# A change to a kernel

A Trainium2 kernel in Tile. Each change is traced through the code before it is run; then its result is given, and at the end why.

## The inputs

From the reference program:

~~~python
kernel_name = 'mk_hybrid_d1_jaxref_r4_f88e99'
~~~

The reference program's inputs, by name, type and shape:

~~~text
L0_attn_a_x: float32 [8, 1024, 256]
L0_attn_a_ln_w: float32 [256]
L0_attn_a_ln_b: float32 [256]
L0_attn_a_Wq: float32 [256, 256]
L0_attn_a_Wk: float32 [256, 256]
L0_attn_a_Wv: float32 [256, 512]
L0_attn_a_Wg: float32 [256, 512]
L0_attn_a_g_norm_w: float32 [128]
L0_attn_a_Wo: float32 [512, 256]
L0_attn_b_wq: float32 [256, 256]
L0_attn_b_bq: float32 [256]
L0_attn_b_wk: float32 [256, 256]
L0_attn_b_bk: float32 [256]
L0_attn_b_wv: float32 [256, 256]
L0_attn_b_bv: float32 [256]
L0_attn_b_wo: float32 [256, 256]
L0_attn_b_bo: float32 [256]
L0_attn_b_rel_bias: float32 [32, 16]
L0_ffn_W_r: float32 [256, 256]
L0_ffn_W_k: float32 [256, 256]
L0_ffn_W_v: float32 [256, 256]
L0_ffn_mu_r: float32 [256]
L0_ffn_mu_k: float32 [256]
~~~

## The kernel

This version passes the check below. Parts that the changes do not touch are left out, as marked.

~~~python
# ... lines 1 to 5 stand in the diff
from concourse import mybir
from concourse._compat import with_exitstack
F32 = mybir.dt.float32
F32R = mybir.dt.float32r
BF16 = mybir.dt.bfloat16
AF = mybir.ActivationFunctionType
ALU = mybir.AluOpType
AX = mybir.AxisListType
PSUM = bass.MemoryType.PSUM
DRAM = bass.MemoryType.DRAM
P = 128
B, T, D = 8, 1024, 256
NT = T // P
ND = D // P
HALF = 512
EPS = 1e-5
RH, RDK, RDV = 4, 64, 128
AH, AHD = 16, 16
# ... lines 24 to 49 stand in the diff
    ("ident", P), ("cos", NT * 32), ("sin", NT * 32), ("dec", 2 * RH), ("gc", RH // 2),
):
    _C[_name] = (_at, _at + _n)
    _at += _n
NCONST = _at
def constants():
    f = np.float32
    c = np.zeros((P, NCONST), f)
    def put(name, a):
        c[:, _C[name][0] : _C[name][1]] = a.reshape(P, -1)
    put("ident", np.eye(P, dtype=f))
    i = np.arange(P)
    inv = f(1.0) / f(10000.0) ** (np.arange(0, RDK, 2, dtype=f) / f(RDK))
    freqs = (np.arange(T, dtype=f)[:, None] * inv[None, :]).astype(f).astype(np.float64)
    tok = lambda a: a.astype(f).reshape(NT, P, 32).transpose(1, 0, 2)
    put("cos", tok(np.cos(freqs)))
    put("sin", tok(np.sin(freqs)))
    gamma = 1.0 - 2.0 ** (-5.0 - np.arange(RH))
    dec = np.concatenate(
# ... lines 69 to 71 left out
    put("dec", dec.astype(f))
    gc = np.zeros((P, RH // 2), f)
    for pr in range(RH // 2):
        gc[:RDK, pr] = gamma[2 * pr] ** P
        gc[RDK:, pr] = gamma[2 * pr + 1] ** P
    put("gc", gc)
    stat = np.zeros((2, NSTAT, T), f)
# ... lines 79 to 93 stand in the diff
        np.log(np.maximum(n, 1).astype(f) / f(half)) / f(np.log(MAXDIST / half)) * f(NBUCK - half)
    ).astype(np.int32)
    bucket = np.maximum(np.where(n < half, n, np.minimum(large, NBUCK - 1)), 0)
    assert (bucket[n >= P] == NBUCK - 1).all()
# ... lines 98 to 104 stand in the diff
    for k in ("Wq", "Wk", "Wv", "Wg", "Wo"):
        out["a_" + k] = a["L0_attn_a_" + k]
    chan = lambda v: v.reshape(ND, P).T
    out["a_ln"] = np.stack([chan(a["L0_attn_a_ln_w"]), chan(a["L0_attn_a_ln_b"])], axis=1)
    out["a_gn"] = a["L0_attn_a_g_norm_w"].reshape(P, 1)
    for k in ("W_r", "W_k", "W_v"):
        out["f_" + k] = a["L0_ffn_" + k].T
    out["f_mu"] = np.stack([chan(a["L0_ffn_mu_r"]), chan(a["L0_ffn_mu_k"])], axis=1)
    for k in ("wq", "wk", "wv", "wo"):
        out["b_" + k] = a["L0_attn_b_" + k].T
    out["b_bqk"] = np.stack([chan(a["L0_attn_b_bq"]), chan(a["L0_attn_b_bk"])], axis=1)
    out["b_bv"] = chan(a["L0_attn_b_bv"])
    out["b_bo"] = a["L0_attn_b_bo"].reshape(1, D)
    out["b_rel"] = a["L0_attn_b_rel_bias"]
    out.update(constants())
    return {k: np.ascontiguousarray(v) for k, v in out.items()}
@with_exitstack
def layer_kernel(ctx: ExitStack, tc: tile.TileContext, ap: dict, out: bass.AP):
    nc = tc.nc
    x = ap["x"]
    nc.scalar.add_instruction(
        mybir.InstLoadActFuncSet(
            name=nc.get_next_instruction_name(), act_func_set_id=0, ins=[], outs=[],
            engine=mybir.EngineType.Activation,
        )
    )
    cpool = ctx.enter_context(tc.tile_pool(name="const", bufs=1))
    work = ctx.enter_context(tc.tile_pool(name="work", bufs=2))
    psum = ctx.enter_context(tc.tile_pool(name="psum", bufs=2, space=PSUM))
# ... lines 134 to 164 stand in the diff
        return cm[:, _C[name][0] : _C[name][1]]
    ident = part("ident")
    cos = part("cos").rearrange("p (n d) -> p n d", n=NT)
    sin = part("sin").rearrange("p (n d) -> p n d", n=NT)
    dec, gc = part("dec"), part("gc")
    ln = const([P, 2, ND], "ln")
    nc.scalar.dma_start(ln, ap["a_ln"])
    halves = lambda shape, name: [const(shape, f"{name}{i}", F32R) for i in range(2)]
# ... lines 173 to 179 stand in the diff
            nc.scalar.copy(w[0][:, c], t)
            nc.vector.tensor_tensor(w[1][:, c], t, w[0][:, c], ALU.subtract)
    split(wqk, ("a_Wq", "a_Wk"))
    wo_a = const([P, RH, D], "wo_a")
    gn = const([P, 1], "gn")
# ... lines 185 to 187 left out
    mhalf = const([P, NT], "mhalf")
    nc.vector.memset(mhalf, -0.5)
    pms = [const([P, NT, 2, 4], f"pm{i}") for i in range(2)]
    for t in pms:
        nc.vector.memset(t, -3.0e38)
    vst = [const([P, 2, AH, VW], f"vst{i}") for i in range(1)]
    for t in vst:
# ... lines 195 to 209 stand in the diff
    wo_b = const([P, ND, D], "wo_b")
    bqk = const([P, 2, ND], "bqk")
    bo = const([2, D], "bo", F32R)
    ones = const([2, P], "ones", F32R)
    def next_ones():
        split(wv_a, ("a_Wv",))
        split(wg_a, ("a_Wg",))
        nc.scalar.dma_start(wo_a, ap["a_Wo"].rearrange("(h p) n -> p h n", p=P))
        nc.scalar.dma_start(gn, ap["a_gn"])
    def scale_out():
# ... lines 220 to 232 stand in the diff
            nc.vector.scalar_tensor_tensor(w[1], t, by, w[0], ALU.mult, ALU.subtract)
# ... lines 234 to 298 stand in the diff
        y = small([P, n], name + "_y", 4)
        nc.gpsimd.tensor_tensor(y, a, mhalf[:, :n], ALU.pow)
        t = small([P, n], name + "_t", 1)
        nc.gpsimd.tensor_tensor(t, y, y, ALU.mult)
        nc.gpsimd.tensor_tensor(t, t, a, ALU.mult)
        nc.gpsimd.tensor_scalar(t, t, -0.5, 1.5, ALU.mult, ALU.add)
        nc.gpsimd.tensor_tensor(y, y, t, ALU.mult)
        return y
    def rstd(var, n, scale, eps, name):
        a = small([P, n], name + "_a", 1)
        nc.gpsimd.tensor_scalar(a, var, scale, eps, ALU.mult, ALU.add)
        return power(a, n, name)
    def moments(xc, name):
        st = small([P, 2, 6], name + "_st", 1)
        mv = small([P, 2, 2], name + "_mv", 4)
# ... lines 314 to 317 left out
        nc.gpsimd.tensor_scalar(less, less, -1.0, 0.0, ALU.mult, ALU.add)
# ... lines 319 to 322 left out
    def turned(src, ps):
        p4 = ps.rearrange("p (c n t) -> p c n t", c=ND, n=2)
        for i in range(2):
            for c in range(ND):
                turn(p4[:, c, i, :], src[:, i, c * P : (c + 1) * P])
        return ps.rearrange("p (c t) -> p c t", c=ND)
    def product(a, b, name):
        m = small([P, 2], name, 4)
        nc.gpsimd.tensor_tensor(m, a, b, ALU.mult)
        return m
    def normed(xc, mv, rs, name):
        z = small([P, 2, D], "z", 2)
# ... lines 335 to 340 left out
    def rows_in(ap2, c):
        return ap2[c * CT : (c + 1) * CT, :].rearrange("(n p) d -> p n d", p=P)
    xc = {}
    def retention(b):
        norms = {}
        def prepare(c):
            t = tile2k("xc", 4).rearrange("p (n d) -> p n d", n=2)
# ... lines 348 to 350 left out
            a = small([P, 4], "a_a", 1)
            nc.gpsimd.tensor_scalar(a[:, 2:4], mv[:, :, 1], 1.0 + EPS, EPS * EPS, ALU.mult, ALU.add)
            nc.gpsimd.tensor_scalar(a[:, 0:2], mv[:, :, 1], 1.0, EPS, ALU.mult, ALU.add)
            rs = power(a, 4, "a")
            rs1, rz = rs[:, 0:2], rs[:, 2:4]
            s1, m1 = small([P, 2], "a_s1", 4), product(mv[:, :, 0], rs1, "a_m1")
            nc.gpsimd.tensor_scalar(s1, rs1, 1.0, 1.0, ALU.mult, ALU.add)
            norms[c] = mv, rz, s1, m1
        def turn_chunk(c):
# ... lines 360 to 366 left out
            ps = turned(z, misc("ntp"))
# ... lines 368 to 378 left out
        def project(n, w, name):
            ps = misc(name)
# ... lines 381 to 384 left out
        def queries_keys(n):
            qps = project(n, wqk, "qps")
# ... lines 387 to 400 left out
        def values(n):
            vps = project(n, wv_a, "vps")
# ... lines 403 to 406 left out
        def gates(n):
            gps = project(n, wg_a, "gps")
# ... lines 409 to 412 left out
        def turn_gated(n):
            gtp = misc("gtp")
# ... lines 415 to 419 left out
        def output(n, gT):
            wps = misc("wps")
# ... lines 422 to 427 left out
        def turned_heads(n):
            ta = tas[n]
            tps = misc("tps").rearrange("p (k t) -> p k t", k=4)
            for k in range(4):
                turn(tps[:, k, :], ta[:, k * P : (k + 1) * P])
            qb = qblks[n % 2]
            for hh in range(2):
                r = slice(hh * RDK, (hh + 1) * RDK)
                nc.scalar.copy(qb[r, :, hh, :], tps[r, 0:2, :])
            kT = small([P, 2, P], "kT", 2)
            nc.scalar.copy(kT, tps[:, 2:4, :])
            return qb, kT
        def scores(qb, kT):
            aps = misc("aps")
            for pr in range(2):
                mm(aps[:, pr * 256 : (pr + 1) * 256], kT[:, pr, :],
                   qb[:, pr].rearrange("p h t -> p (h t)"))
            at = tile2k("at")
            nc.scalar.copy(at, aps)
            a3 = at.rearrange("p (h t) -> p h t", h=RH)
            nc.gpsimd.affine_select(
                out=a3, in_=a3, pattern=[[0, RH], [1, P]], compare_op=ALU.is_ge, fill=0.0,
                base=0, channel_multiplier=-1,
            )
            return at
        def attend(n, qb, at, S):
            vs, gs = vss[n], gss[n]
            ops = misc("ops")
            for h in range(RH):
                o = ops[:, h * RDV : (h + 1) * RDV]
                if S is not None:
                    mm(o, qb[:, h // 2, h % 2, :], S[:, h // 2, :], True, False)
                mm(o, at[:, h * P : (h + 1) * P], vs[:, h * RDV : (h + 1) * RDV], S is None, True)
            ss = small([P, RH], "ss")
            junk = small([P, RDV], "junk", 1)
            for h in range(RH):
                nc.scalar.activation(
                    junk, ops[:, h * RDV : (h + 1) * RDV], AF.Square, accum_out=ss[:, h : h + 1]
                )
            nc.vector.tensor_tensor(gs, gs, ops, ALU.mult)
            ra = small([P, RH], "ao_a", 1)
            nc.vector.scalar_tensor_tensor(
                ra, ss, 1.0 / RDV, dec[:, RH : 2 * RH], ALU.mult, ALU.add
# ... lines 471 to 473 left out
            swift(b == 0).tensor_tensor(g3, g3, rr.unsqueeze(2).to_broadcast([P, RH, RDV]), ALU.mult)
        def state(n, S):
            ta, vs = tas[n], vss[n]
            sps = misc("sps")[:, : RH // 2 * RDV].rearrange("p (r v) -> p r v", v=RDV)
            for pr in range(2):
                for hh in range(2):
                    h = 2 * pr + hh
                    mm(sps[hh * RDK : (hh + 1) * RDK, pr],
                       ta[:, 256 + h * RDK : 256 + (h + 1) * RDK], vs[:, h * RDV : (h + 1) * RDV])
            S2 = small([P, RH // 2, RDV], "S", 2)
            if S is None:
                nc.vector.tensor_copy(S2, sps)
            else:
                nc.vector.tensor_tensor(S2, S, sps, ALU.add)
            for pr in range(RH // 2):
                nc.scalar.activation(S2[:, pr], S2[:, pr], AF.Copy, scale=gc[:, pr : pr + 1])
# ... lines 490 to 562 stand in the diff
            nc.gpsimd.memset(zT[:, :, 0:1], 0.0)
        else:
            nc.gpsimd.tensor_copy(zT[:, :, 0:1], lasts[name, b, ch - 1])
        nc.scalar.copy(zT[:, :, 1 : CT + 1], ps)
        prev, cur = zT[:, :, 0:CT], zT[:, :, 1 : CT + 1]
        xk = work.tile([P, ND, CT], F32, tag="xk" + own, name="xk", bufs=1)
        xr = work.tile([P, ND, CT], F32, tag="xr" + own, name="xr", bufs=1)
        eng.tensor_tensor(xk, cur, prev, ALU.subtract)
        for i, t in ((0, xr), (1, xk)):
            for c in range(ND):
# ... lines 573 to 586 stand in the diff
                for c in range(ND):
                    mm(ps[:, i * D : (i + 1) * D], src[:, c, i * P : (i + 1) * P], w[:, c],
                       c == 0, c == ND - 1)
            return ps
# ... lines 591 to 606 stand in the diff
        d = stk[s][b % 2, p]
# ... lines 608 to 626 stand in the diff
                    for c in range(ND):
# ... lines 628 to 635 stand in the diff
                for blk in range(2):
# ... lines 637 to 649 stand in the diff
                    mm3(vps[:, i * D : (i + 1) * D], [t[:, c, i * P : (i + 1) * P] for t in hT],
                        [t[:, c] for t in wb["wv"]], c == 0, c == ND - 1)
            vs = vst[0]
            nc.scalar.copy(
                vs[:, :, :, 0:AHD], vps.rearrange("p (n h d) -> p n h d", n=2, d=AHD)
            )
            for i in range(2):
                nc.sync.dma_start(
# ... lines 658 to 672 stand in the diff
            t, bass.AP(tensor=ud.tensor, offset=ud.offset + 2 * j * NU,
                       ap=[[1, P], [NU, 2], [1, 2 * P]]),
        )
        return t
    def maxima(b, j):
# ... lines 678 to 732 stand in the diff
        hank = [near_bias(2 * g + i, "hk2", 3) for i in range(2)]
        alone = b == B - 1 and g == NG - 1
        for hf in (1, 0):
            def near_of(kt):
                return [qr for qr in (NT - 2 - kt, NT - 1 - kt) if qr >= 0 and qr // 4 == hf]
            kts = sorted(range(NT), key=lambda kt: (not near_of(kt), kt))
            far = sum(not near_of(kt) for kt in kts)
            kts = [kt for n in range(NT) for kt in (kts[n : n + 1] + kts[NT - far + n : NT - far + n + 1])]
# ... lines 741 to 786 stand in the diff
            ri = small([P, 4, 4], "ri")
            nc.vector.reciprocal(ri, t4[:, :, :, AHD])
            on = work.tile([P, 4, 4 * AHD], F32, tag="on", name="on", bufs=1)
            nc.vector.tensor_tensor(
                on.rearrange("p n (h d) -> p n h d", d=AHD),
                t4[:, :, :, 0:AHD], ri.unsqueeze(3).to_broadcast([P, 4, 4, AHD]), ALU.mult,
            )
# ... lines 794 to 800 stand in the diff
            done.add(("w", b))
# ... lines 802 to 817 stand in the diff
                for k in range(ND):
                    mm(bps[:, i * D : (i + 1) * D], oT[:, k, i * P : (i + 1) * P], wo_b[:, k],
# ... lines 820 to 826 stand in the diff
    def lane(make):
        for b in range(B):
# ... lines 829 to 909 stand in the diff
        for k, v in arrays.items()
# ... lines 911 to 916 stand in the diff
~~~

## The check

Each version is built for the chip and then run in the instruction-level simulator with its race detector on. The run must end, and the outputs must be finite and agree with the reference within bounds. A version can fail by a data race, a semaphore race, a deadlock, NaN or inf, wrong values, a read of memory that it has not written, or a refusal by the build. The simulator fills memory that was never written with NaN and refuses most reads of bytes that still belong to an earlier tile. Tile gives a tile its slot at its first write; tiles of one tag take their slots in the order in which the code first writes them, while other ready work may be reordered; a deadlock over slots is found when the kernel is built.

## Change 1, to the kernel above

~~~diff
--- before.py
+++ after.py
@@ -1,5 +1,4 @@
 from contextlib import ExitStack
-import ml_dtypes
 import numpy as np
 import concourse.bass as bass
 import concourse.tile as tile
@@ -24,26 +23,31 @@
 NG = 4
 NPAIR = AH // 2
 NBUCK, MAXDIST = 32, 128
-Q_PARTS, K_PARTS = (0, 0, 1, 1, 0, 2), (0, 1, 0, 1, 2, 0)
+Q_PARTS, K_PARTS = (0, 0, 1), (0, 1, 0)
+NPART = 2
+HROWS = 64
 N_STEP = NT - 2
 NC, CT = 4, 2 * P
 VW = AHD + 1
-LEAD = 2
-NP1, NS2, NM = 2, 3, 2
-NH = 10
-BESIDE, PACE = 7.7, 32
-SUB = 2
-LP, LQ = 3.0, 6.0
-LF = 12.0
-EXTRA = 8
-LASTB, LASTG = 10.0, 5
+NJ = 5
+NE = 5
+LEAD = 40
+OTHERS = 1330.0
+START = 20.0
+SHARE = 1.08
 LATER = 1
-START = 100.0
-ROW_SHIFT = 6 * AHD
+RETAIN = 1.2
+ROW_SHIFT = 3 * AHD
 ROW_STEP = ROW_SHIFT + 2
-NSTAT = P - ROW_SHIFT
-assert ROW_STEP + 3 * N_STEP <= P
+NSTAT = HROWS - ROW_SHIFT
+assert ROW_STEP + NPART * N_STEP <= HROWS
 NU = 3 * P - 1
+HOLD = {
+    "s": 2.2, "p": 2.4, "qps": 3.6, "vps": 3.2, "gps": 3.4, "gtp": 1.6, "wps": 1.8, "tps": 2.2,
+    "aps": 2.0, "ops": 4.2, "sps": 1.4, "ntp": 2.6, "ftp": 1.6, "kps": 2.0, "rps": 2.0, "yps": 2.1,
+    "btp": 2.3, "qkp": 3.0, "bvp": 2.6, "obt": 1.6, "bop": 2.0, "otp": 1.8, "mxp": 1.2,
+    "ups": 1.5, "bps": 1.5,
+}
 _C = {}
 _at = 0
 for _name, _n in (
@@ -79,15 +83,15 @@
     blk = np.arange(T) // P
     stat[1, 0:2] = 1.0
     for s in range(N_STEP):
-        for part in range(3):
-            r = 2 + 3 * s + part
+        for part in range(NPART):
+            r = 2 + NPART * s + part
             stat[0, r] = (blk >= s + 2)[::-1]
             stat[1, r] = blk == s
-    far = np.zeros((NSTAT, 4), f)
-    far[0:2, 3] = 1.0
+    far = np.zeros((NSTAT, NPART + 1), f)
+    far[0:2, NPART] = 1.0
     for s in range(N_STEP):
-        for part in range(3):
-            far[2 + 3 * s + part, part] = 1.0
+        for part in range(NPART):
+            far[2 + NPART * s + part, part] = 1.0
     n = (NU - 1 - np.arange(NU)) - (P - 1)
     half = NBUCK // 2
     large = half + (
@@ -98,7 +102,7 @@
     hot = np.zeros((NBUCK, NU), f)
     hot[bucket, np.arange(NU)] += 1.0
     hot[0] -= 1.0
-    return {"c_main": c, "c_stat": stat.astype(ml_dtypes.bfloat16), "c_far": far, "c_hot": hot}
+    return {"c_main": c, "c_stat": stat, "c_far": far, "c_hot": hot}
 def laid_out(inp):
     a = {k: np.asarray(v) for k, v in inp.items()}
     out = {"x": a["L0_attn_a_x"]}
@@ -134,31 +138,43 @@
     dram = ctx.enter_context(tc.tile_pool(name="dram", bufs=1, space=DRAM))
     def const(shape, name, dt=F32):
         return cpool.tile(shape, dt, tag=name, name=name)
-    def bank(tag, name, bufs):
-        return psum.tile([P, HALF], F32, tag=tag, name=name, bufs=bufs)
+    def tile2k(tag, bufs=1, dt=F32):
+        return work.tile([P, HALF], dt, tag=tag, name=tag, bufs=bufs)
+    banks = psum.tile([P, 7, HALF], F32, tag="banks", name="banks", bufs=1)
+    until = [0.0] * 7
+    clock = [0.0]
+    def lend(name, n):
+        best = None
+        for b in range(7) if n == 1 else (0, 2, 4):
+            at = max(clock[0], *until[b : b + n]) if n == 2 else max(clock[0], until[b])
+            mate = 0.0 if n == 2 or b == 6 else max(0.0, 0.5 - 0.1 * max(0.0, until[b ^ 1] - at))
+            if best is None or (at + mate, at) < best[:2]:
+                best = (at + mate, at, b)
+        _, at, b = best
+        clock[0] = at
+        until[b : b + n] = [at + HOLD[name]] * n
+        return b
+    def room(n):
+        if n == 1:
+            return min(until)
+        return min(max(until[b], until[b + 1]) for b in (0, 2, 4))
     def misc(name):
-        return bank("m", name, NM)
-    order = mybir.DependencyInfo(mybir.DependencyClass.NoSync, mybir.DependencyReason.DATA)
-    queue = {"lane": None}
-    marks = []
-    def on_pe(ins):
-        lane = queue["lane"]
-        if lane is not None:
-            if queue.get(lane) is not None:
-                tc.add_manual_dep(ins.ins if hasattr(ins, "ins") else ins, queue[lane], order, reason="lane")
-            if len(marks) > PACE:
-                tc.add_manual_dep(ins.ins if hasattr(ins, "ins") else ins, marks[-1 - PACE], order, reason="pace")
-            queue[lane] = (ins.ins if hasattr(ins, "ins") else ins).name
-        else:
-            queue["main"] = (ins.ins if hasattr(ins, "ins") else ins).name
-        return ins
-    def mm(o, lhsT, rhs, start=True, stop=True):
-        on_pe(nc.tensor.matmul(o, lhsT, rhs, start=start, stop=stop))
+        return banks[:, lend(name, 1), :]
+    def pair(name):
+        b = lend(name, 2)
+        return banks[:, b : b + 2, :]
+    def mm(o, lhsT, rhs, start=True, stop=True, share=1.0):
+        nc.tensor.matmul(o, lhsT, rhs, start=start, stop=stop)
+        n = 1
+        for d in rhs.shape[1:]:
+            n *= d
+        clock[0] += share * (0.005 + (4 if rhs.dtype == F32 else 1) * max(n, 64) / 2400.0)
     def mm3(o, lhsT, rhs, first, last):
         for n, (i, j) in enumerate(((1, 0), (0, 1), (0, 0))):
             mm(o, lhsT[i], rhs[j], first and n == 0, last and n == 2)
     def turn(o, i):
-        on_pe(nc.tensor.transpose(o, i, ident))
+        nc.tensor.transpose(o, i, ident)
+        clock[0] += 0.11
     cm = const([P, NCONST], "cm")
     nc.scalar.dma_start(cm, ap["c_main"])
     def part(name):
@@ -173,7 +189,7 @@
     wqk, wv_a, wg_a = (halves([P, ND, 2 * D], n) for n in ("wqk", "wv_a", "wg_a"))
     def split(w, names):
         for c in range(ND):
-            t = work.tile([P, HALF], F32, tag="e", name="wt", bufs=4)
+            t = tile2k(f"xo{c % 2}", 2)
             for s, k in enumerate(names):
                 n = 2 * D // len(names)
                 nc.scalar.dma_start(t[:, s * n : (s + 1) * n], ap[k][c * P : (c + 1) * P])
@@ -195,15 +211,13 @@
         nc.gpsimd.memset(t[:, :, :, AHD:VW], 1.0)
     acc = psum.tile([P, HALF], F32, tag="acc", name="acc", bufs=1)
     nc.vector.memset(acc, 0.0)
-    stk = [dram.tile([2, P // AHD, AH, AHD, T], BF16, name=f"stk{i}", tag=f"stk{i}") for i in range(2)]
+    stk = [dram.tile([2, HROWS // AHD, AH, AHD, T], F32, name=f"stk{i}", tag=f"stk{i}") for i in range(2)]
     vd = [dram.tile([NG, NT, P, 4 * VW], F32, name=f"vd{i}", tag=f"vd{i}") for i in range(2)]
     xd = [dram.tile([T, D], F32, name=f"xd{i}", tag=f"xd{i}") for i in range(B)]
     od = [dram.tile([NT, P, D], F32, name=f"od{i}", tag=f"od{i}") for i in range(B)]
     ud = dram.tile([AH, NU], F32, name="ud", tag="ud")
     def small(shape, name, bufs=2, dt=F32):
         return work.tile(shape, dt, tag=name, name=name, bufs=bufs)
-    def tile2k(tag, bufs=1, dt=F32):
-        return work.tile([P, HALF], dt, tag=tag, name=tag, bufs=bufs)
     mu = const([P, 2, ND], "mu")
     wf = {k: const([P, ND, D], k) for k in ("W_r", "W_k", "W_v")}
     wb = {k: halves([P, ND, D], "b" + k) for k in ("wq", "wk", "wv")}
@@ -220,13 +234,13 @@
         nc.vector.tensor_scalar(wo_a, wo_a, gn, 0.5, ALU.mult, ALU.mult)
     def later():
         while ("q", 0, LATER) not in done:
-            yield 0
+            yield None
         nc.sync.dma_start(mu, ap["f_mu"])
         for k, t in wf.items():
             nc.sync.dma_start(t, ap["f_" + k].rearrange("(c p) n -> p c n", p=P))
         nc.vector.tensor_scalar(wf["W_v"], wf["W_v"], 0.5, None, ALU.mult)
         for k, w in wb.items():
-            t = work.tile([P, ND, D], F32, tag="e", name="wt", bufs=4)
+            t = tile2k("xo0", 2).rearrange("p (c n) -> p c n", c=ND)
             nc.sync.dma_start(t, ap["b_" + k].rearrange("(c p) n -> p c n", p=P))
             by = AHD**-0.5 if k == "wq" else 1.0
             nc.scalar.activation(w[0], t, AF.Copy, scale=by)
@@ -234,65 +248,65 @@
         nc.sync.dma_start(wo_b, ap["b_wo"].rearrange("(c p) n -> p c n", p=P))
         nc.sync.dma_start(bqk, ap["b_bqk"])
         nc.vector.tensor_scalar(bqk[:, 0, :], bqk[:, 0, :], AHD**-0.5, None, ALU.mult)
-        yield 0.1
+        yield 3.0
         rel = small([NBUCK, AH], "rel", 1)
         nc.sync.dma_start(rel, ap["b_rel"])
-        hot = tile2k("e", 4)
+        hot = tile2k("xo1", 2)
         nc.sync.dma_start(hot[:NBUCK, :NU], ap["c_hot"])
         ups = misc("ups")
         mm(ups[:AH, :NU], rel, hot[:NBUCK, :NU])
-        usb = tile2k("e", 4)
+        usb = tile2k("xo1", 2)
         nc.vector.tensor_copy(usb[:AH, :NU], ups[:AH, :NU])
         nc.sync.dma_start(ud, usb[:AH, :NU])
-        yield 2
-        bv, bo1 = small([P, ND], "bv", 1), tile2k("e", 4)[0:1, :D]
+        yield 3.0
+        bv, bo1 = small([P, ND], "bv", 1), tile2k("ob0")[0:1, :D]
         nc.sync.dma_start(bv, ap["b_bv"])
         nc.sync.dma_start(bo1, ap["b_bo"])
         bps = misc("bps")
         for c in range(ND):
             mm(bps[0:1, :D], bv[:, c : c + 1], wo_b[:, c], c == 0, c == ND - 1)
         nc.vector.tensor_tensor(bo1, bo1, bps[0:1, :D], ALU.add)
-        bos = [tile2k("e", 4, F32R)[0:1, :D] for _ in range(2)]
-        one = tile2k("e", 4)[0:2, :P]
+        bos = [tile2k("xo1", 2, F32R)[0:1, :D] for _ in range(2)]
+        one = tile2k("ob1")[0:2, :P]
         nc.vector.memset(one, 1.0)
         nc.vector.tensor_copy(ones, one)
         nc.vector.tensor_copy(bos[0], bo1)
         nc.vector.tensor_tensor(bos[1], bo1, bos[0], ALU.subtract)
-        both = tile2k("e", 4)[0:2, :D]
+        both = tile2k("xo0", 2)[0:2, :D]
         for i in range(2):
             nc.sync.dma_start(both[i : i + 1], bos[i].bitcast(F32))
         nc.vector.tensor_copy(bo, both)
-        yield 4
+        yield 1.0
         c_stat = ap["c_stat"]
         for i in range(2):
-            for r in range(ROW_SHIFT, P, AHD):
-                nc.sync.dma_start(
-                    stk[0][i, r // AHD],
-                    bass.AP(tensor=c_stat.tensor, offset=c_stat.offset + (r - ROW_SHIFT) * T,
-                            ap=[[0, AH], [T, AHD], [1, T]]),
-                )
-        stat = work.tile([P, T], BF16, tag="k", name="stat", bufs=NH)
+            nc.sync.dma_start(
+                stk[0][i, ROW_SHIFT // AHD],
+                bass.AP(tensor=c_stat.tensor, offset=c_stat.offset, ap=[[0, AH], [T, AHD], [1, T]]),
+            )
+        stat = work.tile([P, T], F32, tag="k", name="stat", bufs=NJ)
         nc.sync.dma_start(stat[:NSTAT], c_stat[1])
-        far = small([NSTAT, 4], "far", 1)
+        far = small([NSTAT, NPART + 1], "far", 1)
         nc.sync.dma_start(far, ap["c_far"])
         d31, d0 = small([NSTAT, AH], "d31", 1), small([NSTAT, AH], "d0", 1)
         nc.sync.dma_start(d31, ap["b_rel"][NBUCK - 1].partition_broadcast(NSTAT))
         nc.sync.dma_start(d0, ap["b_rel"][0].partition_broadcast(NSTAT))
         nc.vector.tensor_tensor(d31, d31, d0, ALU.subtract)
         fac = small([NSTAT, AH], "fac", 1)
-        nc.vector.tensor_scalar(fac, d31, 0.0, far[:, 3:4], ALU.mult, ALU.add)
-        for part in range(3):
-            db = small([NSTAT, AH], f"db{part}", 1, BF16)
+        nc.vector.tensor_scalar(fac, d31, 0.0, far[:, NPART : NPART + 1], ALU.mult, ALU.add)
+        for part in range(NPART):
+            db = small([NSTAT, AH], f"db{part}", 1, F32R)
             nc.vector.tensor_copy(db, d31)
-            nc.vector.tensor_tensor(d31, d31, db, ALU.subtract)
-            nc.vector.scalar_tensor_tensor(fac, db, far[:, part : part + 1], fac, ALU.mult, ALU.add)
+            nc.vector.tensor_tensor(d31, d31, db.bitcast(F32), ALU.subtract)
+            nc.vector.scalar_tensor_tensor(
+                fac, db.bitcast(F32), far[:, part : part + 1], fac, ALU.mult, ALU.add
+            )
         for h in range(AH):
-            kr = work.tile([P, T], BF16, tag="k", name="kr", bufs=NH)[:NSTAT]
+            kr = work.tile([P, T], F32, tag="k", name="kr", bufs=NJ)[:NSTAT]
             nc.vector.tensor_scalar(kr, stat[:NSTAT], fac[:, h : h + 1], None, ALU.mult)
             for i in range(2):
-                nc.sync.dma_start(stk[1][i, ROW_SHIFT // AHD :, h], kr)
+                nc.sync.dma_start(stk[1][i, ROW_SHIFT // AHD, h], kr)
             if h % 4 == 3:
-                yield 0.1
+                yield 0.0
     def swift(alone):
         return nc.vector if alone else nc.gpsimd
     def power(a, n, name):
@@ -490,73 +504,73 @@
             return S2
         S, gT = None, None
         while len(xc) >= 4:
-            yield 0
+            yield None
         prepare(0)
-        yield 0.1
+        yield 7.0
         nTs[0] = turn_chunk(0)
-        yield 2
+        yield RETAIN
         queries_keys(0)
         if b == 0:
             next_ones()
-        yield 6
+        yield RETAIN
         values(0)
         while len(xc) >= 4:
-            yield 0
+            yield None
         prepare(1)
-        yield 6
+        yield RETAIN
         qb, kT = turned_heads(0)
-        yield 2
+        yield RETAIN
         gates(0)
         if b == 0:
             scale_out()
-        yield 6
+        yield RETAIN
         at = scores(qb, kT)
-        yield 4
+        yield RETAIN
         for n in range(NT):
             more = n + 1 < NT
             if more:
                 queries_keys(n + 1)
                 done.add(("q", b, n + 1))
-                yield 6
+                yield RETAIN
             if n > 0:
                 gT = turn_gated(n - 1)
-                yield 2
+                yield RETAIN
             if more:
                 values(n + 1)
-                yield 6
+                yield RETAIN
             attend(n, qb, at, S)
-            yield 8
+            yield RETAIN
             if more:
                 S = state(n, S)
-                yield 4
+                yield RETAIN
             if n > 0:
                 output(n - 1, gT)
-                yield 8
+                yield RETAIN
             if more:
                 qb, kT = turned_heads(n + 1)
-                yield 2
+                yield RETAIN
                 gates(n + 1)
-                yield 6
+                yield RETAIN
                 if n % 2 == 0 and n + 2 < NT:
                     nTs[n // 2 + 1] = turn_chunk(n // 2 + 1)
                     if n // 2 + 2 < NC:
                         while len(xc) >= 4:
-                            yield 0
+                            yield None
                         prepare(n // 2 + 2)
-                    yield 2
+                    yield RETAIN
                 at = scores(qb, kT)
-                yield 4
+                yield RETAIN
         gT = turn_gated(NT - 1)
-        yield 2
+        yield RETAIN
         output(NT - 1, gT)
-        yield 8
+        yield RETAIN
     lasts = {}
     def ffn_chunk(xt, b, ch, name, own):
         eng = swift(name == "f" and b == 0 or name == "g" and b == B - 1)
         mv, rs = stats(xt, name)
-        yield 0.1
+        yield 7.0
         while ch > 0 and (name, b, ch - 1) not in lasts:
-            yield 0
+            yield None
         ps = turned(normed(xt, mv, rs, name), misc("ftp"))
         zT = work.tile([P, ND, CT + 1], F32, tag="zT" + own, name="zT", bufs=1)
         if ch == 0:
@@ -573,14 +587,14 @@
                 nc.vector.scalar_tensor_tensor(t[:, c], xk[:, c], mu[:, i, c : c + 1], prev[:, c], ALU.mult, ALU.add)
         lasts[name, b, ch] = small([P, ND, 1], name + "_last")
         nc.gpsimd.tensor_copy(lasts[name, b, ch], zT[:, :, CT : CT + 1])
-        yield 2
+        yield 5.0
         kps = misc("kps").rearrange("p (d t) -> p d t", d=ND)
         for d in range(ND):
             for c in range(ND):
                 mm(kps[:, d], wf["W_k"][:, c, d * P : (d + 1) * P], xk[:, c], c == 0, c == ND - 1)
         nc.scalar.activation(xk, kps, AF.Relu)
         eng.tensor_tensor(xk, xk, xk, ALU.mult)
-        yield 8
+        yield 0.8
         def to_tokens(src, w, name):
             ps = misc(name)
             for i in range(2):
@@ -591,16 +605,16 @@
         rps = to_tokens(xr, wf["W_r"], "rps")
         er = xr.rearrange("p c t -> p (c t)")
         nc.scalar.activation(er, rps, AF.Tanh, scale=0.5)
-        yield 8
+        yield 1.8
         yps = to_tokens(xk, wf["W_v"], "yps")
         nc.vector.scalar_tensor_tensor(er, er, 1.0, yps, ALU.add, ALU.mult)
         xf = xt.rearrange("p n d -> p (n d)")
         eng.tensor_tensor(xf, xf, er, ALU.add)
-        yield 8
+        yield 2.5
     def ffn_front(b):
         for c in range(NC):
             while ("r", b, c) not in done:
-                yield 0
+                yield None
             yield from ffn_chunk(xc[b, c], b, c, "f", "f")
             done.add(("f", b, c))
     def rows_of(s, b, t0, p):
@@ -608,19 +622,19 @@
         return bass.AP(tensor=d.tensor, offset=d.offset + t0, ap=[[T, P], [P * T, 2], [1, CT]])
     def project_b(b):
         while b >= 2 and (("w", b - 2) not in done or ("p", b - 2) not in done):
-            yield 0
+            yield None
         for ch in range(NC):
             while ("f", b, ch) not in done:
-                yield 0
+                yield None
             mv, rs = stats(xc[b, ch], "b")
-            yield 0.1
+            yield 7.0
             xt = xc.pop((b, ch))
             ps = turned(normed(xt, mv, rs, "b"), misc("btp"))
             nc.sync.dma_start(rows_in(xd[b], ch), xt)
             hT = [work.tile([P, ND, CT], F32R, tag=f"hT{i}", name="hT", bufs=1) for i in range(2)]
             nc.scalar.copy(hT[0], ps)
             nc.vector.tensor_tensor(hT[1], ps, hT[0], ALU.subtract)
-            yield 2
+            yield 2.2
             for s, w in ((0, "wq"), (1, "wk")):
                 ps = misc("qkp").rearrange("p (k t) -> p k t", k=2)
                 for blk in range(2):
@@ -628,8 +642,8 @@
                         mm3(ps[:, blk], [t[:, c, blk * P : (blk + 1) * P] for t in wb[w]],
                             [t[:, c] for t in hT], c == 0, c == ND - 1)
                 pt = [
-                    work.tile([P, 2, CT], BF16, tag=f"qk{i}", name=f"qk{i}", bufs=2)
-                    for i in range(3)
+                    work.tile([P, 2, CT], F32R, tag=f"qk{i}", name=f"qk{i}", bufs=2)
+                    for i in range(NPART)
                 ]
                 res = work.tile([P, 2, CT], F32, tag="res", name="res", bufs=1)
                 step = slice(None, None, -1) if s == 0 else slice(None)
@@ -637,13 +651,11 @@
                     bias = bqk[:, s, blk : blk + 1]
                     nc.scalar.activation(res[:, blk, step], ps[:, blk], AF.Identity, bias=bias)
                 nc.scalar.copy(pt[0], res)
-                swift(b == 0).tensor_tensor(res, res, pt[0], ALU.subtract)
-                swift(b == 0).tensor_scalar(pt[1], res, 1.0, 0.0, ALU.mult, ALU.add)
-                swift(b == 0).tensor_tensor(pt[2], res, pt[1], ALU.subtract)
+                swift(b == 0).tensor_tensor(pt[1], res, pt[0], ALU.subtract)
                 t0 = (NC - 1 - ch if s == 0 else ch) * CT
                 for p, i in enumerate((Q_PARTS, K_PARTS)[s]):
-                    nc.sync.dma_start(rows_of(s, b, t0, p), pt[i])
-                yield 6
+                    nc.sync.dma_start(rows_of(s, b, t0, p), pt[i].bitcast(F32))
+                yield 0.3
             vps = misc("bvp")
             for i in range(2):
                 for c in range(ND):
@@ -658,15 +670,23 @@
                     vd[b % 2][:, 2 * ch + i].rearrange("g p w -> p g w"),
                     vs[:, i].rearrange("p (g h) d -> p g (h d)", g=NG),
                 )
-            yield 6
+            yield 0.3
         done.add(("j", b))
     stacks = {}
-    def load_head(b, h):
-        q = work.tile([P, T], BF16, tag="q", name="q", bufs=NH)
-        k = work.tile([P, T], BF16, tag="k", name="k", bufs=NH)
-        for s, t in ((0, q), (1, k)):
-            nc.sync.dma_start(t, stk[s][b % 2, :, h])
-        stacks[b, h] = (q, k)
+    def load_pair(b, j):
+        q = work.tile([P, T], F32R, tag="q", name="q", bufs=NJ)
+        k = work.tile([P, T], F32R, tag="k", name="k", bufs=NJ)
+        for hh in range(2):
+            for s, t in ((1, k), (0, q)):
+                nc.sync.dma_start(
+                    t[hh * HROWS : (hh + 1) * HROWS, :].bitcast(F32), stk[s][b % 2, :, 2 * j + hh]
+                )
+        stacks[b, j] = (q, k)
+    def two(ps, q, k, qc, kc, queries):
+        for hh in range(2):
+            r = slice(hh * HROWS, (hh + 1) * HROWS)
+            a, m = (k[r, kc], q[r, qc]) if not queries else (q[r, qc], k[r, kc])
+            mm(ps[:, hh, :], a, m, share=0.5)
     def near_bias(j, tag, bufs):
         t = work.tile([P, 2, 2 * P], F32, tag=tag, name=tag, bufs=bufs)
         nc.sync.dma_start(
@@ -678,55 +698,56 @@
         pm = pms[j % 2]
         hank = near_bias(j, "hk1", 2)
         junk = work.tile([P, 2 * P], BF16, tag="jmax", name="jmax", bufs=1)
+        q, k = stacks[b, j]
         for qr in range(NT):
             qb = NT - 1 - qr
             for hf in range(2):
-                for hh in range(2):
-                    q, k = stacks[b, 2 * j + hh]
-                    t = bank("p1", "p1", NP1)
-                    mm(t, q[:, qr * P : (qr + 1) * P], k[:, hf * HALF : (hf + 1) * HALF])
-                    near = [kb for kb in (qb - 1, qb) if kb >= 0 and kb // 4 == hf]
-                    base = 2 * hf
-                    if near:
-                        c0, c1 = (near[0] % 4) * P, (near[-1] % 4 + 1) * P
-                        h0 = (near[0] - qb + 1) * P
+                t = pair("p")
+                two(t, q, k, slice(qr * P, (qr + 1) * P), slice(hf * HALF, (hf + 1) * HALF), True)
+                near = [kb for kb in (qb - 1, qb) if kb >= 0 and kb // 4 == hf]
+                base = 2 * hf
+                rest = t
+                if near:
+                    c0, c1 = (near[0] % 4) * P, (near[-1] % 4 + 1) * P
+                    h0 = (near[0] - qb + 1) * P
+                    for hh in range(2):
                         nc.vector.tensor_tensor_reduce(
-                            out=junk[:, : c1 - c0], in0=t[:, c0:c1],
+                            out=junk[:, : c1 - c0], in0=t[:, hh, c0:c1],
                             in1=hank[:, hh, h0 : h0 + c1 - c0],
                             scale=1.0, scalar=-3.0e38, op0=ALU.add, op1=ALU.max,
                             accum_out=pm[:, qr, hh, base : base + 1],
                         )
-                        if c0 == 0:
-                            rest = t[:, c1:]
-                        elif c1 == HALF:
-                            rest = t[:, :c0]
-                        else:
-                            rest = t.rearrange("p (a w) -> p a w", w=P)[:, 0:4:3, :]
-                        nc.vector.tensor_reduce(
-                            pm[:, qr, hh, base + 1 : base + 2], rest,
-                            AX.X if len(rest.shape) == 2 else AX.XY, ALU.max,
-                        )
+                    base += 1
+                    if c0 == 0:
+                        rest = t[:, :, c1:]
+                    elif c1 == HALF:
+                        rest = t[:, :, :c0]
                     else:
-                        nc.vector.tensor_reduce(pm[:, qr, hh, base : base + 1], t, AX.X, ALU.max)
-                    yield
+                        rest = t.rearrange("p h (a w) -> p h a w", w=P)[:, :, 0:4:3, :]
+                nc.vector.tensor_reduce(
+                    pm[:, qr, :, base], rest, AX.X if len(rest.shape) == 3 else AX.XY, ALU.max
+                )
+                yield
+    def shift(b, j):
+        pm = pms[j % 2]
         mx = small([P, 2, NT], "mx")
         nc.vector.tensor_reduce(
             mx.rearrange("p h n -> p n h"), pm, AX.X, ALU.max, negate=True
         )
-        ps = bank("p1", "mxp", NP1)
-        on_pe(nc.tensor.transpose(ps[: 2 * NT, :P], mx.rearrange("p h n -> p (h n)"), ident))
-        mr = small([2 * NT, 2, P], "mr", 2, BF16)
+        ps = misc("mxp")
+        turn(ps[: 2 * NT, :P], mx.rearrange("p h n -> p (h n)"))
+        mr = small([2 * NT, 2, P], "mr", 2, F32R)
         nc.scalar.copy(mr[:, 0, :], ps[: 2 * NT, :P])
         nc.vector.tensor_tensor(mr[:, 1, :], ps[: 2 * NT, :P], mr[:, 0, :], ALU.subtract)
-        md = dram.tile([2, NT, 2, P], BF16, name="md", tag="md", bufs=3)
-        nc.sync.dma_start(md.rearrange("h n s t -> (h n) s t"), mr)
+        md = dram.tile([2, NT, 2, P], F32, name="md", tag="md", bufs=3)
+        nc.sync.dma_start(md.rearrange("h n s t -> (h n) s t"), mr.bitcast(F32))
+        q, _ = stacks[b, j]
         for hh in range(2):
-            q, _ = stacks[b, 2 * j + hh]
+            r = hh * HROWS + ROW_SHIFT
             nc.sync.dma_start(
-                q[ROW_SHIFT : ROW_SHIFT + 2, :].rearrange("s (n t) -> s n t", n=NT),
+                q[r : r + 2, :].bitcast(F32).rearrange("s (n t) -> s n t", n=NT),
                 md[hh].rearrange("n s t -> s n t"),
             )
-        yield
     def weigh(b, g):
         va = work.tile([P, NT, 4 * VW], F32, tag="va", name="va", bufs=2)
         nc.sync.dma_start(va, vd[b % 2][g].rearrange("n p w -> p n w"))
@@ -741,46 +762,52 @@
             kts = list(dict.fromkeys(kts))
             turns = [kts, [kts[n ^ 1] for n in range(NT)]]
             def values(n, es):
-                for j, e in enumerate(es):
-                    kt = turns[j % 2][n]
-                    mm(acc[32 * j : 32 * j + VW, :], va[:, kt, j * VW : (j + 1) * VW], e,
-                       n == 0, n == NT - 1)
+                for j in range(4):
+                    kt = turns[j // 2][n]
+                    mm(acc[32 * j : 32 * j + VW, :], va[:, kt, j * VW : (j + 1) * VW],
+                       es[j // 2][:, j % 2, :], n == 0, n == NT - 1, share=0.28)
             last = None
             for n in range(NT):
                 es = []
-                for jj in range(4):
-                    kt = turns[jj % 2][n]
+                for pr in range(2):
+                    kt = turns[pr][n]
                     near = near_of(kt)
-                    q, k = stacks[b, 4 * g + jj]
-                    ps = bank("s2", "s2", NS2)
-                    mm(ps, k[:, kt * P : (kt + 1) * P], q[:, hf * HALF : (hf + 1) * HALF])
-                    e = work.tile([P, HALF], F32, tag="e", name="e", bufs=4)
+                    q, k = stacks[b, 2 * g + pr]
+                    ps = pair("s")
+                    two(ps, q, k, slice(hf * HALF, (hf + 1) * HALF), slice(kt * P, (kt + 1) * P), False)
+                    e = work.tile([P, 2, HALF], F32, tag="e2", name="e2", bufs=NE)
                     if near:
                         c0, c1 = (near[0] % 4) * P, (near[-1] % 4 + 1) * P
                         h0 = (near[0] - (NT - 2 - kt)) * P
-                        u = hank[jj // 2][:, jj % 2, h0 : h0 + c1 - c0]
+                        u = hank[pr][:, :, h0 : h0 + c1 - c0]
+                        part = e[:, :, c0:c1]
                         if alone:
-                            nc.vector.tensor_tensor(e[:, c0:c1], ps[:, c0:c1], u, ALU.add)
+                            nc.vector.tensor_tensor(part, ps[:, :, c0:c1], u, ALU.add)
                         else:
-                            nc.scalar.copy(e[:, c0:c1], ps[:, c0:c1])
-                            nc.gpsimd.tensor_tensor(e[:, c0:c1], e[:, c0:c1], u, ALU.add)
-                        for a0, a1 in ((0, c0), (c1, HALF)):
-                            if a1 > a0:
-                                nc.scalar.activation(e[:, a0:a1], ps[:, a0:a1], AF.Exp)
-                        nc.scalar.activation(e[:, c0:c1], e[:, c0:c1], AF.Exp)
+                            nc.scalar.copy(part, ps[:, :, c0:c1])
+                            nc.gpsimd.tensor_tensor(part, part, u, ALU.add)
+                        if c0 == P and c1 == 3 * P:
+                            cut4 = lambda t: t.rearrange("p h (a w) -> p h a w", w=P)[:, :, 0:4:3, :]
+                            nc.scalar.activation(cut4(e), cut4(ps), AF.Exp)
+                        else:
+                            for a0, a1 in ((0, c0), (c1, HALF)):
+                                if a1 > a0:
+                                    nc.scalar.activation(e[:, :, a0:a1], ps[:, :, a0:a1], AF.Exp)
+                        nc.scalar.activation(part, part, AF.Exp)
                     else:
                         nc.scalar.activation(e, ps, AF.Exp)
                     es.append(e)
-                    if jj < 3:
+                    if pr == 0:
                         yield
                 if last is not None:
                     values(*last)
                 last = (n, es)
                 yield
             values(*last)
-            o = tile2k("e", 4)
+            o = tile2k("o")
             nc.scalar.copy(o, acc)
-            tp = bank("s2", "otp", NS2)
+            yield
+            tp = misc("otp")
             t4 = tp.rearrange("p (n h d) -> p n h d", n=4, d=32)
             for i in range(4):
                 turn(tp[:, i * P : (i + 1) * P], o[:, i * P : (i + 1) * P])
@@ -794,7 +821,6 @@
             nc.sync.dma_start(
                 od[b][4 * hf : 4 * hf + 4, :, 64 * g : 64 * g + 64].rearrange("n p d -> p n d"), on
             )
-            yield
             if g == NG - 1:
                 done.add(("w", b, 1 - hf))
         if g == NG - 1:
@@ -802,16 +828,17 @@
     def back(b, odd):
         for c in range(odd, NC, 2):
             while ("w", b, c // 2) not in done:
-                yield 0
+                yield None
             xt = work.tile([P, 2, D], F32, tag=f"xo{odd}", name="xo", bufs=2)
             nc.sync.dma_start(xt, rows_in(xd[b], c))
             qr = NT - 2 - 2 * c
             on = work.tile([P, 2, D], F32, tag=f"ob{odd}", name="ob", bufs=1)
             nc.sync.dma_start(on, od[b][qr : qr + 2].rearrange("n p d -> p n d"))
+            yield 6.0
             ps = turned(on, misc("obt"))
             oT = on.rearrange("p n d -> p (n d)").rearrange("p (c t) -> p c t", c=ND)
             nc.scalar.copy(oT[:, :, ::-1], ps)
-            yield 2
+            yield 1.5
             bps = misc("bop")
             for i in range(2):
                 mm(bps[:, i * D : (i + 1) * D], ones, bo, True, False)
@@ -820,7 +847,7 @@
                        False, k == ND - 1)
             xf = xt.rearrange("p n d -> p (n d)")
             nc.vector.tensor_tensor(xf, xf, bps, ALU.add)
-            yield 8
+            yield 1.5
             yield from ffn_chunk(xt, b, c, "g", str(odd))
             nc.sync.dma_start(rows_in(out[b], c), xt)
     done = set()
@@ -829,81 +856,95 @@
             yield from make(b)
     def ahead(b):
         while b >= 2 and ("j", b - 2) not in done:
-            yield 0
+            yield None
         yield from retention(b)
-    def others():
-        yield from later()
-    def mostly():
-        for b in range(B):
-            yield from ahead(b)
     def even(b):
         yield from back(b, 0)
     def odd(b):
         yield from back(b, 1)
-    fronts = [
-        (i, make)
-        for i, make in enumerate((lane(project_b), lane(ffn_front), mostly(), others()))
-    ]
-    backs = [(len(fronts) + i, make) for i, make in enumerate((lane(even), lane(odd)))]
-    clock = [0.0]
-    LAG0 = {0: LF, 1: LF, 2: 0.0, 3: 0.0}
-    LAG2 = {0: LP, 1: LP, 2: LQ, 3: 0.0}
-    stamp = {}
-    def step(lanes, lag=None):
+    fronts = [[lane(project_b), 0.0], [lane(ffn_front), 0.0], [lane(ahead), 0.0], [later(), 0.0]]
+    backs = [[lane(even), 0.0], [lane(odd), 0.0]]
+    spent = [0.0]
+    def step(lanes, now):
         for _ in range(len(lanes)):
-            i, g = lanes.pop(0)
-            if lag is not None and clock[0] - stamp.get(i, -1e9) < lag[i]:
-                lanes.append((i, g))
+            entry = lanes.pop(0)
+            if now is not None and entry[1] > now:
+                lanes.append(entry)
                 continue
-            queue["lane"] = i
-            cost = next(g, None)
-            queue["lane"] = None
-            if cost is not None:
-                lanes.append((i, g))
-            if cost:
-                clock[0] += cost
-                stamp[i] = clock[0]
-                return cost
-        return None
-    def beside(credit, until=None):
-        while until not in done if until else credit > 0.0:
-            cost = step(fronts, None if marks else LAG2 if ('r', 0, 3) in done else LAG0) or step(fronts) or step(backs)
-            if cost is None:
-                assert until is None
+            at = clock[0]
+            rest = next(entry[0], "end")
+            if rest == "end":
+                continue
+            lanes.append(entry)
+            if rest is not None:
+                entry[1] = clock[0] + rest
+                spent[0] += clock[0] - at
+                return True
+        return False
+    def soonest():
+        return min((e[1] for e in fronts + backs), default=0.0)
+    def alone(until=None):
+        while until not in done if until else fronts or backs:
+            if step(fronts, clock[0]) or step(backs, clock[0]):
+                continue
+            late = [e[1] for e in fronts + backs if e[1] > clock[0]]
+            if late:
+                clock[0] = min(late)
+            elif not (step(fronts, None) or step(backs, None)):
+                assert until is None and not fronts and not backs
                 break
-            credit -= cost
-        return min(credit, 0.0)
+    def beside(credit):
+        while credit > 0.0:
+            at = clock[0]
+            if not (step(fronts, at) or step(backs, at)):
+                break
+            credit -= clock[0] - at
+        return credit
     def all_maxima():
+        todo = None
+        load_pair(0, 0)
         for b in range(B):
             for j in range(NPAIR):
-                if j == 0:
-                    beside(0.0, ("j", b))
-                for h in (2 * j, 2 * j + 1):
-                    load_head(b, h)
-                yield from maxima(b, j)
-            done.add(("p", b))
+                after = (b, j + 1) if j + 1 < NPAIR else (b + 1, 0)
+                for n, _ in enumerate(maxima(b, j)):
+                    if n == 0 and after[0] < B:
+                        if after[1] == 0:
+                            alone(("j", after[0]))
+                        load_pair(*after)
+                    if n == 2 and todo is not None:
+                        shift(*todo)
+                        todo = None
+                    if n == 2 * NT - 1:
+                        todo = (b, j)
+                        if j == NPAIR - 1:
+                            done.add(("p", b))
+                    yield
+        yield
+        shift(*todo)
+        yield
     def all_weighed():
         for b in range(B):
             for g in range(NG):
                 yield from weigh(b, g)
+    alone(("j", 0))
     first, second = all_maxima(), all_weighed()
-    beside(0.0, ("j", 0))
-    if START:
-        beside(START)
-    for _ in range(LEAD * (4 * NT + 1) + EXTRA):
+    total = B * NG * 2 * (2 * NT + 1)
+    left = OTHERS - spent[0]
+    for _ in range(LEAD):
         next(first)
+        beside(START / LEAD)
     credit = 0.0
     for n, _ in enumerate(second):
         next(first, None)
-        if n % SUB == SUB - 1:
-            marks.append(queue["main"])
-            clock[0] += 2.5 * SUB
-            credit = beside(credit + (BESIDE if n < (B * NG - LASTG) * (8 * NT + 2) else LASTB) * SUB / 3.667)
-    beside(1e9)
+        credit = beside(min(credit + SHARE * (OTHERS - spent[0]) / (total - n), 6.0))
+    alone()
+    print("others", spent[0], "clock", clock[0], "before", left)
 def kernel(**inputs):
     import concourse.bacc as bacc
     from concourse.bass_utils import run_bass_kernel_spmd
-    nc = bacc.Bacc("TRN2", target_bir_lowering=False, num_devices=1)
+    nc = bacc.Bacc(
+        "TRN2", target_bir_lowering=False, num_devices=1, dynamic_dma_scratch_size=1024
+    )
     arrays = {f"in_{k}": v for k, v in laid_out(inputs).items()}
     aps = {
         k[3:]: nc.dram_tensor(k, v.shape, mybir.dt.from_np(v.dtype), kind="ExternalInput").ap()
@@ -911,6 +952,7 @@
     }
     out = nc.dram_tensor("out_0", (B, T, D), F32, kind="ExternalOutput").ap()
     with tile.TileContext(nc, schedule_with_timeline_sim=True) as tc:
-        layer_kernel(tc, aps, out)
+        with tc.manual_schedule(engines={mybir.EngineType.PE}):
+            layer_kernel(tc, aps, out)
     r = run_bass_kernel_spmd(nc, [arrays], core_ids=[0])
     return r.results[0]["out_0"]
~~~

### Trace

1. Hunks in order.
 - Header: two parts instead of three, `HROWS = 64`, `NJ = 5`, `NE = 5`, `LEAD = 40`, and a `HOLD` table.
 - Constants: `stat` becomes fp32 with 2 rows per step.
 - PSUM: tags m, p1 and s2 become one tile `banks` [128, 7, 512], handed out by `lend`. The manual dependencies are removed.
 - `stk` becomes fp32 with 64 rows per head.
 - Setup: temporaries move from tag "e" to xo0, xo1, ob0 and ob1. `stat` and `kr` use tag "k" with 5 slots.
 - Lanes: yields now carry waits. Projection writes two F32R parts.
 - `load_head` becomes `load_pair`, putting two heads in one tile, with `two` issuing row-tiled matmuls. `maxima` is split, with `shift` separate.
 - `weigh` works on pairs with tag e2. The driver is rewritten.
 - `kernel`: DMA scratch is 1024, and `tc.manual_schedule(engines={PE})` wraps the layer.

2. PSUM size. `banks` takes 7 × 2 KiB and `acc` 2 KiB, which makes 8 banks of 8. A `pair` starts at 0, 2 or 4, so it never reaches bank 6 or `acc`. Every name passed to `misc` or `pair` must be a key of `HOLD`: p, s, qps, vps, gps, gtp, wps, tps, aps, ops, sps, ntp, ftp, kps, rps, yps, btp, qkp, bvp, obt, bop, otp, mxp, ups and bps are all there. No KeyError.

3. Row tiles. `two` issues K=64 matmuls from partitions 0 and 64. The Trainium skill's PSUM page says different row tiles must not write one bank at the same time. Here the outputs are `ps[:, 0, :]` and `ps[:, 1, :]`, which are adjacent banks, so the pair does not meet in one bank. Each output is 512 fp32, one bank.

4. Row layout. Three parts × 16 rows = 48 = `ROW_SHIFT`; `ROW_STEP` = 50; 50 + 2·6 = 62 ≤ 64; `NSTAT` = 16. `stk[0][i, 3]` receives 16 rows of `c_stat` for all 16 heads, and `stk[1][i, 3, h]` receives `kr`, [16, T]. Parts 0 to 2 are written by `rows_of` with p in 0..2. All 64 rows are therefore written before `load_pair`, which runs after `("j", b)`. The writes of `later` precede it only if that lane has run. Its gate `("q", 0, 1)` opens early, and access tracking orders what is traced. The q·k products keep q0k0, q0k1 and q1k0, the usual split, so the numbers look sound.

5. Shift rows. Rows 48 and 49 of stk[0] are zero from `stat[0]`, so `maxima` sees unshifted scores. `shift` later writes q rows 48, 49 and 112, 113. It is called at n == 2 of the next pair, that is, after the last maximum of its own pair. Ordered by tile accesses.

6. `pm` columns. With hf=1 and near blocks, base 2 is written by the fused op and 3 by the reduce; without near blocks, only column 2 is written. Untouched columns hold -3e38 from the memset. The reduce writes [P, 2] from [P, 2, w], or from a 4-D view with XY. Consistent.

7. Does the driver's order fit five q and k slots? Each `maxima` yields 8 × 2 = 16 times. Call s the count of `next(first)`. Pair p (numbered over all batches) has its first matmul at s = 16p + 1, and its tiles are requested at s = 16(p−1) + 1. The LEAD loop gives s = 1..40. In main iteration n, `second` first reaches its yield n and then `first` runs step s = 41 + n.

8. `weigh` yields twice per n, which is 16, plus once after `nc.scalar.copy(o, acc)`, so 17 per hf and 34 per g. That matches `total = B * NG * 2 * (2 * NT + 1)`. Each g consumes two pairs, 32 maxima steps. So `first` gains two steps on `second` per g, and nothing in `all_maxima` holds it back except the batch condition `("j", after[0])`.

9. First trip, g = 0: at iteration 0 s has reached 40. `shift` of pair 1 is at s = 35, so the weighing has its shifts. Pair 5 needs the slot of pair 0. Pair 0's last read is n=7, pr=0 of the second hf, local yield 17 + 14 = 31, iteration 31. Pair 5's first matmul is s = 81, iteration 40. There are nine iterations of room.

10. Middle trips: for weighing g, pair 2g is last read in iteration 34g + 31, and pair 2g+5 is first multiplied in iteration 16(2g+5) + 1 − 41 = 32g + 40. The room is 9 − 2g. At g = 4 it is 1: last read in 167, first use in 168. At g = 5 the last read of pair 10 is in iteration 201, while pair 15 is first multiplied in iteration 200, one earlier.

11. Could another slot be free for pair 15 at that point? Tags "q" and "k" have 5 slots each. Pairs 10, 11, 12, 13 and 14 have all been written, since their maxima matmuls precede. Pairs 10 and 11 are still being weighed, and 12 to 14 have yet to be. The `stat` and `kr` tiles were freed long before and give no sixth slot. So the DMAs of pair 15 wait for pair 10's release, which waits for the score matmul of iteration 201.

12. Could the tensor engine take iteration 201 first? The body is under `with tc.manual_schedule(engines={mybir.EngineType.PE})`, and the old per-lane dependencies are gone. By its name this keeps the PE instructions in the written order, which the bank clock in `lend` also presupposes. The matmul of pair 15 then stands ahead of the read that frees its operand. PE waits for the load, the load for the slot, and the slot for a later PE instruction: a cycle.

13. Last trips: for g = 29, pair 58 is last read in 34·29 + 31 = 1017, and pair 63 is first multiplied in 968. The gap is 49 iterations, so a miscount by one or two at g = 5 would not remove the cycle. `beside` adds only other lanes' work and does not slow `first`.

14. Remaining places. `e2` has 5 slots; at most two es of the last n and two new ones live at once, so it fits. `dram` md is declared with `bufs=3`, and each tile is used within `shift`. SBUF growth is offset by smaller scratch and fewer e tiles; the total cannot be formed from the printed lines. F32R tiles are bitcast to F32 for DMA, so no cast is requested from the SP queue.

15. Weighing. Layout, banks and row tiles close. The slot count for q and k does not: with PE in code order, the producer runs past five live pairs at g = 5, on every schedule. The builder should find this cycle over slots. The remaining doubts are the exact freedom `manual_schedule` leaves and the unsummed SBUF space. The forecast is a deadlock at build.

Verdict before the run: it deadlocks (chance of passing: 12 in 100).

### Result

The version deadlocked.

~~~text
DeadlockException: Deadlock detected!
Tile zT_9438 (needed by I-9439, InstMemset from kernel.py::577) is waiting for a slot of tag 'zT0' of pool 'work' (bufs=1); all of that tag's slots are held by zT_7873.
Tile k_7191 (needed by I-7192, InstDMACopy from kernel.py::681) is waiting for a slot of tag 'k' (without tag= or offset=, a tile's tag is its name) of pool 'work' (bufs=5); all of that tag's slots are held by k_5285, k_5595, k_6051, k_6459, k_6856.
Tile q_7190 (needed by I-7193, InstDMACopy from kernel.py::681) is waiting for a slot of tag 'q' (without tag= or offset=, a tile's tag is its name) of pool 'work' (bufs=5); all of that tag's slots are held by q_5284, q_5594, q_6050, q_6458, q_6855.
Tile hk2_8028 (needed by I-8029, InstDMACopy from kernel.py::692) is waiting for a slot of tag 'hk2' (without tag= or offset=, a tile's tag is its name) of pool 'work' (bufs=3); all of that tag's slots are held by hk2_6918, hk2_6920, hk2_8026.
Tile va_8683 (needed by I-8684, InstDMACopy from kernel.py::753) is waiting for a slot of tag 'va' (without tag= or offset=, a tile's tag is its name) of pool 'work' (bufs=2); all of that tag's slots are held by va_6916, va_8024.
Tile xo_10499 (needed by I-10500, InstDMACopy from kernel.py::833) is waiting for a slot of tag 'xo0' of pool 'work' (bufs=2); all of that tag's slots are held by xo_7277, xo_9107.
Tile xo_10504 (needed by I-10505, InstDMACopy from kernel.py::833) is waiting for a slot of tag 'xo1' of pool 'work' (bufs=2); all of that tag's slots are held by xo_7282, xo_9111.
Tile hk1_8535 (needed by I-8536, InstDMACopy from kernel.py::692) is waiting for a slot of tag 'hk1' (without tag= or offset=, a tile's tag is its name) of pool 'work' (bufs=2); all of that tag's slots are held by hk1_7643, hk1_8256.
[cut]
~~~

## Trying a fix

Steps 10 to 12 found this fault. `q_7190` and `k_7191` are pair 15; their five holders are pairs 10 to 14. `va_6916` follows `q_6855` and precedes `q_7190`, which fits `g = 5`. `first` must advance only 32 steps per 34 iterations.

~~~diff
--- before.py
+++ after.py
@@ -936,5 +936,6 @@
     credit = 0.0
     for n, _ in enumerate(second):
-        next(first, None)
+        if n % (2 * NT + 1) < 2 * NT:
+            next(first, None)
         credit = beside(min(credit + SHARE * (OTHERS - spent[0]) / (total - n), 6.0))
     alone()
~~~

Skipping one step in each 17 stops the drift. Pair 2g's last read is in iteration 34g + 31 and pair 2g + 5's first matmul in 34g + 42, for every g. The second pair's shift needs step 32g + 35, and 32g + 40 have run. The final shift, step 1026, precedes g = 31 with 1032 run. A hidden slot cycle among the other lanes, SBUF space or wrong values remain possible. Chance of passing: 68 in 100.

The patched version passed the check.

The pass confirms that holding `first` to 32 steps per 34 iterations removes the slot cycle, and that no second build fault or wrong value was hidden; no chip ran it. The patch cures the fault for the check. It gives up only the maxima step beside the last iteration of each half. The forecast's "for every g" is too wide: pair 2g + 5 exists only up to g = 29. No other printed place needs the same mend.

## Why change 1 failed

The deciding rule comes from the code and the message: a slot that is freed only by a later instruction of an engine kept in code order cannot serve an earlier instruction of that engine.

The kernel before the change was balanced. In `weigh` a half gave 32 yields in its loop and one after, 66 per group; in `maxima` a pair gave 32 and a trailing one, 66 for two pairs. The change dropped the trailing yield of `maxima` and kept the extra one of `weigh`.

On a chip. The build stops while the instructions are being ordered, so no program exists and nothing reaches a chip.

The trace in hindsight. The forecast was right, and by the right cause. Steps 8 to 12 decided it; 34 against 32, 167 and 168, then 201 and 200, recount correctly, as does 1017 against 968.

Step 14 is false where it has "fewer e tiles". Tag e had 4 slots of 2 KiB; e2 has 5 of 4 KiB, so 8 KiB became 20 KiB. The q and k tags stay at 20 KiB each.

Step 12 read the PE order from the name of `manual_schedule`; the deadlock bears that out. The patched version, with the same tiles, closes the doubt over SBUF space. No second fault was named, and none showed.

To carry over. When two generators are advanced in lockstep over a fixed number of slots on an engine kept in code order, count the yields of each per shared unit of work and follow the lead to the last group, since a gain of even two per group can use up the room that the head start left, if enough groups follow.
